# A change to a kernel

A Trainium2 kernel in raw Bass. Each change is traced through the code before it is run; then its result is given, and at the end why.

## The inputs

The reference program's inputs, by name, type and shape:

~~~text
L0_attn_z: float32 [4, 1024, 128]
L0_attn_ln_scale: float32 [128]
L0_attn_ln_bias: float32 [128]
L0_attn_w_qkv: float32 [128, 384]
L0_attn_w_proj: float32 [128, 128]
L0_attn_b_proj: float32 [128]
L0_ffn_W_r: float32 [128, 128]
L0_ffn_W_k: float32 [128, 128]
L0_ffn_W_v: float32 [128, 128]
L0_ffn_mu_r: float32 [128]
L0_ffn_mu_k: float32 [128]
L1_attn_W_attn: float32 [128, 384]
L1_attn_W_proj: float32 [128, 128]
L1_ffn_Wg: float32 [8, 128]
L1_ffn_W1: float32 [8, 128, 512]
L1_ffn_b1: float32 [8, 512]
L1_ffn_W2: float32 [8, 512, 128]
L1_ffn_b2: float32 [8, 128]
~~~

## The kernel

This version passes the check below. Parts that the changes do not touch are left out, as marked.

~~~python
import concourse.bass as bass
from concourse import mybir
from contextlib import ExitStack
F32 = mybir.dt.float32
BF16 = mybir.dt.bfloat16
I32 = mybir.dt.int32
ALU = mybir.AluOpType
ACT = mybir.ActivationFunctionType
AX = mybir.AxisListType
P = 128
B, T, D, H, HD = 4, 1024, 128, 16, 8
NT = B * T // P
TB = T // P
EPS = 1e-5
ATT_SCALE = float(HD) ** -0.5
NPART = 3
ROWS = NPART * NPART * HD
KROWS = 96
HQ = 4
QUADS = B * H // HQ
LM = 64
PAIRS = H // 2
NPAIR = B * PAIRS
# ... lines 24 to 29 stand in the diff
class Link:
    def __init__(self, eng, sem, turn=None, per=0, start=0):
        self.eng, self.sem, self.turn, self.per, self.n = eng, sem, turn, per, start
    def __call__(self, ins):
        self.n += 1
        ins.then_inc(self.sem, 1)
        self.eng.wait_ge(self.sem, self.n if self.turn is None else self.turn * self.per + self.n)
    def end(self):
        assert self.n == self.per, self.n
def at(turn, per, k):
    return turn * per + k
def over_last(ap, n):
    return ap.unsqueeze(2).broadcast_to([ap.shape[0], ap.shape[1], n])
class Program:
    pass
def make(nc, ctx, ins):
    g = Program()
    g.nc = nc
    (g.x_in, g.ln_scale, g.ln_bias, g.w_qkv, g.w_proj, g.b_proj, g.W_r, g.W_k, g.W_v, g.mu_r, g.mu_k,
     g.W_attn, g.W_proj, g.Wg, g.W1, g.b1, g.W2, g.b2, g.out) = ins
    g.sb = lambda name, shape, dt=F32: ctx.enter_context(nc.sbuf_tensor(name, shape, dt))
# ... lines 51 to 64 stand in the diff
    g.wproj0 = g.sb("wproj0", [P, P])
    g.wrT = g.sb("wrT", [P, P])
    g.wkT = g.sb("wkT", [P, P])
# ... lines 68 to 70 left out
    g.wgT = g.sb("wgT", [P, E])
    g.b1T = g.sb("b1T", [P, E * HC])
# ... lines 73 to 75 left out
    g.mask4 = g.sb("mask4", [P, 4])
    g.headmask = g.sb("headmask", [P, H])
    g.q_ops = g.dram("q_ops", [QUADS, HQ, ROWS + NPART, T], BF16)
# ... lines 79 to 86 stand in the diff
def setup(g, ctx):
    nc, sem = g.nc, g.sem
    with ExitStack() as mem:
        raw = mem.enter_context(nc.sbuf_tensor("w_raw", [P, 3 * D], F32))
        wrkv = mem.enter_context(nc.sbuf_tensor("wrkv_raw", [P, 3, D], F32))
        wg = mem.enter_context(nc.sbuf_tensor("wg_raw", [E, D], F32))
        b1raw = mem.enter_context(nc.sbuf_tensor("b1_raw", [E * HC, P], F32))
        zeros = mem.enter_context(nc.sbuf_tensor("zeros", [P, NPART * T // 2], F32))
    with nc.Block() as block:
        @block.sync
        def _(sp):
            xin = g.x_in.rearrange("b (n p) d -> p (b n) d", p=P)
            for b in range(B):
                sp.dma_start(g.X[:, b * TB:(b + 1) * TB, :], xin[:, b * TB:(b + 1) * TB, :])\
                  .then_inc(sem("setup_moved"), 16)
            for i, w in enumerate((g.W_r, g.W_k, g.W_v)):
                sp.dma_start(wrkv[:, i, :], w[:, :]).then_inc(sem("w_loaded"), 16)
            sp.dma_start(wg[:, :], g.Wg[:, :]).then_inc(sem("w_loaded"), 16)
            sp.dma_start(b1raw[:, :], g.b1.rearrange("e (c p) -> (e c) p", p=P)).then_inc(sem("w_loaded"), 16)
            sp.dma_start(raw[:, :], g.w_qkv[:, :]).then_inc(sem("w_loaded"), 16)
            sp.dma_start(g.wproj0[:, :], g.w_proj[:, :]).then_inc(sem("setup_moved"), 16)
            sp.dma_start(g.wqkv1[:, :], g.W_attn[:, :]).then_inc(sem("setup_moved"), 16)
            sp.dma_start(g.wproj1[:, :], g.W_proj[:, :]).then_inc(sem("setup_moved"), 16)
            sp.dma_start(g.bproj[:, :], g.b_proj.rearrange("(a n) -> a n", a=1).broadcast_to([P, D]))\
              .then_inc(sem("setup_moved"), 16)
            for i, v in enumerate((g.ln_scale, g.ln_bias, g.mu_r, g.mu_k)):
                sp.dma_start(g.cols[:, i:i + 1], v.rearrange("(p a) -> p a", a=1))\
                  .then_inc(sem("w_loaded"), 16)
            sp.wait_ge(sem("zeros_set"), 1)
            sp.dma_start(g.q_ops.rearrange("q h r t -> (q h) r t")[:, ROWS:ROWS + NPART, :],
                         zeros[0:QUADS * HQ, 0:NPART * T // 2].bitcast(BF16).rearrange("p (r t) -> p r t", r=NPART))\
              .then_inc(sem("setup_moved"), 16)
            sp.wait_ge(sem("setup_moved"), 16 * (B + 4 + 1))
        @block.gpsimd
        def _(pool):
            link = Link(pool, sem("pool_step"))
            link(nc.gpsimd.memset(g.ident[:, :], 0.0))
            nc.gpsimd.affine_select(out=g.ident[:, :], in_=g.ident[:, :], compare_op=ALU.not_equal, fill=1.0,
                                    base=0, pattern=[[-1, P]], channel_multiplier=1).then_inc(sem("ident_set"), 1)
            link(nc.gpsimd.memset(g.headmask[:, :], float(LM) / T))
            link(nc.gpsimd.affine_select(out=g.headmask[:, :], in_=g.headmask[:, :], compare_op=ALU.is_ge,
                                         fill=0.0, base=0, pattern=[[-HD, H]], channel_multiplier=1))
            link(nc.gpsimd.affine_select(out=g.headmask[:, :], in_=g.headmask[:, :], compare_op=ALU.is_ge,
                                         fill=0.0, base=HD - 1, pattern=[[HD, H]], channel_multiplier=-1))
            nc.gpsimd.memset(zeros[:, :], 0.0).then_inc(sem("zeros_set"), 1)
            pool.wait_ge(sem("zeros_set"), 1)
            nc.gpsimd.memset(g.eps_pow[:, :], -0.5)
            g.pool_steps = link.n
        @block.vector
        def _(dve):
            dve.wait_ge(sem("zeros_set"), 1)
            link = Link(dve, sem("dve_step"))
            link(nc.vector.reduce_sum(g.mask4[:, :], g.headmask[:, :].rearrange("p (j i) -> p i j", i=4), AX.X))
            nc.vector.tensor_scalar(g.mask4[:, :], g.mask4[:, :], float(T) / LM, None, ALU.mult)
            dve.wait_ge(sem("w_loaded"), 16 * 10)
            for c in range(3):
                nc.vector.tensor_copy(g.wqkv0[:, c, :], raw[:, :].rearrange("p (n c) -> p n c", c=3)[:, :, c])
            nc.vector.tensor_scalar(g.cols[:, 4:6], g.cols[:, 2:4], -1.0, 1.0, ALU.mult, ALU.add)
            dve.wait_ge(sem("wT_ready"), 1)
            for i, dst in enumerate((g.wrT, g.wkT, g.wvT)):
                nc.vector.tensor_copy(dst[:, :], g.ps[:, i * P:(i + 1) * P])
            nc.vector.tensor_copy(g.wgT[:, :], g.ps[:, 3 * P:3 * P + E])
            nc.vector.tensor_copy(g.b1T[:, :], g.bank(1)[:, 0:E * HC])
            g.dve_steps = link.n
        @block.tensor
        def _(pe):
            pe.wait_ge(sem("ident_set"), 1)
            pe.wait_ge(sem("w_loaded"), 16 * 10)
            for i in range(3):
                nc.tensor.transpose(g.ps[:, i * P:(i + 1) * P], wrkv[:, i, :], g.ident[:, :])
            nc.tensor.transpose(g.ps[:, 3 * P:3 * P + E], wg[:, :], g.ident[0:E, 0:E])
            nc.tensor.transpose(g.bank(1)[:, 0:E * HC], b1raw[:, :], g.ident[0:E * HC, 0:E * HC])\
              .then_inc(sem("wT_ready"), 1)
# ... lines 160 to 162 left out
        last = nc.tensor.matmul(dst[:, t * n:(t + 1) * n], lhs[:, t * P:(t + 1) * P], rhs, start=True, stop=True)
# ... lines 164 to 166 left out
        last = nc.tensor.matmul(dst[:, j * BANK:(j + 1) * BANK], lhs, rhs[:, j * BANK:(j + 1) * BANK],
                                start=True, stop=True)
# ... lines 169 to 178 left out
def layer0_inputs(g):
    nc, sem = g.nc, g.sem
    with ExitStack() as mem:
        sb = lambda name, shape, dt=F32: mem.enter_context(nc.sbuf_tensor(name, shape, dt))
# ... lines 183 to 200 left out
        sg = sb("a_sg", [P, T])
# ... lines 202 to 210 left out
    with nc.Block() as block:
        @block.vector
        def _(dve):
            def norm(n, part, before=True):
                link = Link(dve, sem("a_norm"), n, NORM_LINKS, (0, 3, 5, 7)[part])
# ... lines 216 to 220 left out
                elif part == 1:
                    link(nc.vector.tensor_tensor(sq[:, :, :], xc[:, :, :], xc[:, :, :], ALU.mult))
                    link(nc.vector.reduce_sum(ss8, sq[:, :, :], AX.X))
                    nc.vector.tensor_scalar(v8, ss8, 1.0 / D, EPS, ALU.mult, ALU.add).then_inc(sem("a_var"), 1)
                elif part == 2:
# ... lines 226 to 233 left out
                    nc.vector.tensor_scalar(v28, t8, 1.0 / D, EPS, ALU.mult, ALU.add).then_inc(sem("a_var"), 1)
# ... lines 235 to 239 left out
            def batch(b, before, more):
                link = Link(dve, sem("a_dve"), b, 2)
                dve.wait_ge(sem("a_xnT"), at(b, 1, 1))
                for j, dst in enumerate((xrT, xkT)):
                    link(nc.vector.tensor_scalar(tmp[:, :], xnT[:, 0:T], g.cols[:, 4 + j:5 + j], None, ALU.mult))
                    nc.vector.scalar_tensor_tensor(dst[:, :], xnT[:, 1:T + 1], g.cols[:, 2 + j:3 + j], tmp[:, :],
                                                   ALU.mult, ALU.add).then_inc(sem("a_shifted"), 1)
# ... lines 247 to 283 left out
        def _(pool):
            nc.gpsimd.memset(vs[:, :, :, HD:2 * HD], 1.0).then_inc(sem("a_const"), 1)
            with pool.Fori(0, B) as b:
                pool.wait_ge(sem("a_var"), at(b, 2, 1))
                nc.gpsimd.tensor_tensor(rstd8, v8, g.eps_pow[:, :], ALU.pow).then_inc(sem("a_rstd"), 1)
                pool.wait_ge(sem("a_var"), at(b, 2, 2))
                nc.gpsimd.tensor_tensor(r28, v28, g.eps_pow[:, :], ALU.pow).then_inc(sem("a_rstd"), 1)
                pool.wait_ge(sem("a_xn"), at(b, 1, 1))
                nc.gpsimd.tensor_tensor(g.XN[:, bass.ds(b * TB, TB), :], xnb[:, :, :],
                                        g.bproj[:, :].unsqueeze(1).broadcast_to([P, TB, D]), ALU.add)\
                  .then_inc(sem("a_xn_kept"), 1)
        @block.scalar
        def _(act):
            def batch(b, before, more):
                act.wait_ge(sem("a_T_ps"), at(b, 2, 1))
                act.activation(xnT[:, 1:T + 1], D0, ACT.Copy).then_inc(sem("a_xnT"), 1)
# ... lines 300 to 302 left out
                for j, src in enumerate((D2, D3)):
# ... lines 304 to 306 left out
                    act.activation(part[j][0][:, :], src, ACT.Copy).then_inc(sem("a_part1"), 1)
                if before:
                    act.wait_ge(sem("a_stored1"), b * (16 * 2 * NPART))
                for j in range(2):
                    act.wait_ge(sem("a_res"), at(b, 2, j + 1))
                    act.activation(part[j][1][:, :], res[j][:, :], ACT.Copy).then_inc(sem("a_part2"), 1)
# ... lines 313 to 317 left out
                act.activation(vs[:, :, :, 0:HD].rearrange("p h n d -> p n h d"),
                               D0.rearrange("p (n h d) -> p n h d", h=H, d=HD), ACT.Copy).then_inc(sem("a_vs"), 1)
                act.wait_ge(sem("a_r"), at(b, 1, 1))
                act.activation(rg[:, :], D1, ACT.Sigmoid).then_inc(sem("a_sigr"), 1)
                act.wait_ge(sem("a_prod"), at(b, 1, 1))
                act.activation(sg[:, :], pr[:, :], ACT.Sigmoid).then_inc(sem("a_sigp"), 1)
            all_batches(act, batch)
        @block.tensor
        def _(pe):
# ... lines 327 to 354 left out
        def _(sp):
            def batch(b, before, more):
                for i in range(NPART):
                    sp.wait_ge(sem(f"a_part{i + 1}"), at(b, 2, 2))
                    for j, ops in enumerate((g.q_ops, g.k_ops)):
                        for m in range(NPART):
                            r = NPART * i + m if j == 0 else NPART * m + i
                            dst = ops[bass.ds(b * (H // HQ), H // HQ), :, r * HD:(r + 1) * HD, :]
                            sp.dma_start(dst.rearrange("q h d t -> (q h) d t"), part[j][i][:, :])\
                              .then_inc(sem(f"a_stored{i}"), 16)
                sp.wait_ge(sem("a_vs"), at(b, 1, 1))
                sp.wait_ge(sem("a_const"), 2)
                sp.dma_start(g.v_ops[bass.ds(b * (H // HQ), H // HQ), :, :, :].rearrange("q p h n -> p q h n"),
                             vs[:, :, :, :].rearrange("p (q h) n c -> p q h (n c)", q=H // HQ))\
                  .then_inc(sem("a_v_stored"), 16)
            all_batches(sp, batch)
            for i in range(NPART):
                sp.wait_ge(sem(f"a_stored{i}"), 16 * 2 * NPART * B)
            sp.wait_ge(sem("a_v_stored"), 16 * B)
SLOTS = 3
UNITS = 32
GROUPS = UNITS // 2
MAXES = 64
ITEMS = MAXES + 1
LATE = 4
# ... lines 380 to 385 stand in the diff
        sb = lambda name, shape, dt=F32: mem.enter_context(nc.sbuf_tensor(name, shape, dt))
        q = [sb(f"b_q{c}", [KROWS, HQ, T], BF16) for c in range(SLOTS)]
        k = [sb(f"b_k{c}", [KROWS, HQ, T], BF16) for c in range(SLOTS)]
        v = [sb(f"b_v{c}", [P, HQ * P + 2 * HD]) for c in range(SLOTS)]
        ex = sb("b_exp_ring", [P, E_RING, 2, BANK])
        acc = sb("b_acc", [P, 2, BANK])
        mx = sb("b_mx", [P, MAXES])
        m = sb("b_m", [P, HQ * TB])
# ... lines 394 to 400 stand in the diff
    last_quad = lambda j, c: isinstance(j, int) and j * SLOTS + c == QUADS - 1
    beyond = lambda j, c: isinstance(j, int) and j * SLOTS + c >= QUADS
    through = lambda u: ITEMS + (u + 1 + LEAD) * ITEMS // UNITS
# ... lines 404 to 414 left out
    with nc.Block() as block:
        @block.vector
        def _(dve):
# ... lines 418 to 421 left out
            nc.vector.memset(credit[:, 4:5], 0.0).then_inc(sem("b_exp_done"), 2)
            def item(j, n, c, block):
# ... lines 424 to 426 left out
                if block is not None:
                    if (n % ITEMS, block) == (LATE + 1, LATE) and isinstance(j, int) and j * SLOTS + c == 0:
                        nc.vector.memset(credit[:, 5:6], 0.0).then_inc(sem("b_max_done"), 1)
# ... lines 430 to 441 left out
                link = Link(dve, sem("b_dve"), j, 3 * SLOTS, 3 * c)
# ... lines 443 to 457 left out
        def _(act):
            def evacuate(j, half):
# ... lines 460 to 462 left out
                act.activation(acc[:, s, :], AV, ACT.Copy).then_inc(sem("b_acc"), 1)
            def quad(j, c, carry, flush):
                for u in range(UNITS):
# ... lines 466 to 469 left out
                    act.activation(ex[:, n % E_RING, :, :], g.bank(b, 2).rearrange("p (h t) -> p h t", h=2),
                                   ACT.Exp, scale=ATT_SCALE).then_inc(sem("b_exp_done"), 1)
# ... lines 472 to 483 left out
        def _(pe):
# ... lines 485 to 512 left out
            def quad(j, c, carry, flush):
                s = c % SLOTS
                for u in range(UNITS):
                    n = UNITS * c + u
                    half, kb, pair = u // 16, u // 2 % TB, u % 2
# ... lines 518 to 539 left out
            with pe.Fori(0, LOOPED) as j:
# ... lines 541 to 544 left out
        @block.gpsimd
        def _(pool):
            nc.gpsimd.memset(credit[:, 0:1], 0.0).then_inc(sem("b_av"), 3)
            nc.gpsimd.memset(credit[:, 1:2], 0.0).then_inc(sem("b_acc"), 1)
# ... lines 549 to 554 stand in the diff
                one = bass.ds(quad, 1)
                sp.dma_start(q[c][0:ROWS + NPART, :, :], g.q_ops[one, :, :, :].rearrange("a h r t -> (a r) h t"))\
                  .then_inc(sem(f"b_loaded{c}"), 16)
                sp.dma_start(k[c][0:ROWS, :, :], g.k_ops[one, :, :, :].rearrange("a h r t -> (a r) h t"))\
# ... lines 559 to 561 left out
            def store_maxima(j, c):
                n = ITEMS * (c + 1) + (1 if last_quad(j, c) else LATE + 1)
                sp.wait_ge(sem("b_max_done"), j * (SLOTS * ITEMS) + n)
                for i in range(NPART):
                    dst = q[c % SLOTS][ROWS + i:ROWS + i + 1, :, :].rearrange("r h (t x) -> r (h t) x", x=P)
                    sp.dma_start(dst, neg[:, i, :]).then_inc(sem("b_m_loaded"), 16)
            def store_half(j, c, half):
                sp.wait_ge(sem("b_acc"), val(j, 2, c, half + 1 + 1))
                for h in range(HQ):
                    dst = g.av_out[bass.ds(j * SLOTS + c, 1), h, :, half * BANK:(half + 1) * BANK]
                    sp.dma_start(dst.rearrange("a r t -> (a r) t"), acc[32 * h:32 * h + 2 * HD, half, :])\
# ... lines 573 to 583 left out
                load(c, c)
                if c == 0:
                    sp.wait_ge(sem("b_loaded0"), 16 * 3)
# ... lines 587 to 595 stand in the diff
            for c in range(SLOTS + 1):
# ... lines 597 to 603 stand in the diff
    nc, sem = g.nc, g.sem
    g.LG = g.sb("logits", [P, NT, E])
    g.KS = g.sb("k_softmax", [P, NPAIR, LM])
# ... lines 607 to 609 left out
    g.CW = g.sb("choice_weight", [P, TOPK, NT])
    g.gates = g.sb("r_gates", [P, NT, E])
    g.gx = g.sb("r_gx", [P, NT, E])
    g.oh = g.sb("r_onehot", [P, TOPK, NT, E])
    g.rsum = g.sb("r_sum", [P, NT])
    g.fold = g.sb("r_fold", [P, TOPK * NT, 6])
    g.idx = g.sb("r_idx", [P, TOPK, NT])
    g.upper = g.sb("r_upper", [P, P])
    g.ones = g.sb("r_ones", [P, P])
    g.iint = g.sb("r_iota_int", [P, E + TOPK * NT], I32)
    g.iof = g.sb("r_iota", [P, E + TOPK * NT])
    with ExitStack() as mem:
        sb = lambda name, shape, dt=F32: mem.enter_context(nc.sbuf_tensor(name, shape, dt))
# ... lines 623 to 646 left out
        credit = sb("c_credit", [P, 2])
# ... lines 648 to 654 left out
    with nc.Block() as block:
        @block.vector
        def _(dve):
            def router(part):
                link = Link(dve, sem("dve_step"), start=g.dve_steps)
# ... lines 660 to 689 left out
            def norm(n, part):
                mine = bass.ds(n * TB, TB)
                link = Link(dve, sem("c_norm"), n, NORM_LINKS, (0, 0, 1, 4, 5, 6)[part])
                if part == 0:
                    dve.wait_ge(sem("c_s"), at(n, 1, 1))
                    nc.vector.tensor_tensor(t1[:, :, :], tiles(D0), g.XN[:, mine, :], ALU.add).then_inc(sem("c_t1"), 1)
                    dve.wait_ge(sem("c_t1"), at(n, 1, 1))
                if part == 1:
# ... lines 698 to 700 left out
                    nc.vector.tensor_tensor(xb[:, :, :], g.X[:, mine, :], t1[:, :, :], ALU.add).then_inc(sem("c_x"), 1)
# ... lines 702 to 708 left out
                if part == 4:
                    link(nc.vector.reduce_sum(ss8, t1[:, :, :], AX.X))
                    nc.vector.tensor_scalar(v8, ss8, 1.0 / D, EPS, ALU.mult, ALU.add).then_inc(sem("c_var"), 1)
# ... lines 712 to 718 left out
            def batch(b, more):
                link = Link(dve, sem("c_dve"), b, 6)
# ... lines 721 to 729 left out
                nc.vector.tensor_scalar(kl[:, :], ksums, float(LM) / T, None, ALU.mult).then_inc(sem("c_landmarks"), 1)
                dve.wait_ge(sem("c_K_ps"), at(b, 1, 1))
                link(nc.vector.reduce_max(kmx, KPS, AX.X))
                nc.vector.tensor_tensor(kx[:, :, :], KPS, over_last(kmx, LM), ALU.subtract).then_inc(sem("c_kx"), 1)
                for p in range(PAIRS):
                    dve.wait_ge(sem("c_n_ps"), at(b, PAIRS, p + 1))
                    nc.vector.reduce_max(nm[:, p:p + 1], (D1, D2)[p % 2], AX.X, negate=True).then_inc(sem("c_nm"), 1)
                    if p == 0:
# ... lines 738 to 740 left out
                        nc.vector.tensor_tensor(g.KS[:, bass.ds(b * PAIRS, PAIRS), :], ke[:, :, :],
                                                over_last(krec, LM), ALU.mult).then_inc(sem("c_K"), 1)
                        dve.wait_ge(sem("c_zeroed"), 2)
                        for i in range(2):
                            half = slice(LM * i, LM * i + LM)
                            nc.vector.tensor_tensor(g.KB[half, bass.ds(b * PAIRS, PAIRS), half], ke[half, :, :],
                                                    over_last(krec[half, :], LM), ALU.mult).then_inc(sem("c_K"), 1)
# ... lines 748 to 757 left out
                for r in range(2):
                    for i in range(2):
                        half = slice(LM * i, LM * i + LM)
                        src = g.bank(1)[half, r * P:(r + 1) * P].rearrange("p (j c) -> p j c", j=4)
                        c = (2 * r + i) * HD
                        dst = g.NV[half, bass.ds(b * PAIRS, PAIRS), :].rearrange("p (j r) d -> p j r d", r=2)
# ... lines 764 to 779 left out
        def _(pool):
            nc.gpsimd.memset(credit[:, 0:1], 0.0).then_inc(sem("c_q_kept"), 16)
            nc.gpsimd.memset(credit[:, 1:2], 0.0).then_inc(sem("c_nv_kept"), 4)
            def rstd(n):
                pool.wait_ge(sem("c_var"), at(n, 1, 1))
                nc.gpsimd.tensor_tensor(rstd8, v8, g.eps_pow[:, :], ALU.pow).then_inc(sem("c_rstd"), 1)
            rstd(0)
            nc.gpsimd.memset(g.KB[:, :, :], 0.0).then_inc(sem("c_zeroed"), 1)
            nc.gpsimd.memset(g.NV[:, NPAIR:, :], 0.0).then_inc(sem("c_zeroed"), 1)
            link = Link(pool, sem("pool_step"), start=g.pool_steps)
            link(nc.gpsimd.memset(g.upper[:, :], 1.0))
            link(nc.gpsimd.affine_select(out=g.upper[:, :], in_=g.upper[:, :], compare_op=ALU.is_gt, fill=0.0,
                                         base=0, pattern=[[1, P]], channel_multiplier=-1))
            nc.gpsimd.memset(g.ones[:, :], 1.0)
            nc.gpsimd.iota(g.iint[:, 0:E], pattern=[[1, E]], base=-E, channel_multiplier=0)
            link(nc.gpsimd.iota(g.iint[:, E:], pattern=[[P, TOPK * NT]], base=E * CAP, channel_multiplier=1))
            nc.gpsimd.tensor_copy(g.iof[:, :], g.iint[:, :]).then_inc(sem("r_iota"), 1)
            with pool.Fori(1, B) as n:
                rstd(n)
            g.pool_steps = link.n
        @block.scalar
        def _(act):
            def keep_x(n):
                act.wait_ge(sem("c_x"), at(n, 1, 1))
                act.activation(g.X[:, bass.ds(n * TB, TB), :], xb[:, :, :], ACT.Copy).then_inc(sem("c_x_kept"), 1)
            def keep_xn(n):
                act.wait_ge(sem("c_xn"), at(n, 1, 1))
                act.activation(g.XN[:, bass.ds(n * TB, TB), :], xnb[:, :, :], ACT.Copy).then_inc(sem("c_xn_kept"), 1)
            def batch(b, more):
                act.wait_ge(sem("c_xT_ps"), at(b, 1, 1))
                act.activation(xT[:, :], D0, ACT.Copy).then_inc(sem("c_xT"), 1)
                act.wait_ge(sem("c_q_ps"), at(b, 1, 1))
                act.wait_ge(sem("c_q_kept"), at(b, 16, 16))
                act.activation(qT[:, :], D1, ACT.Copy).then_inc(sem("c_qT"), 1)
                act.wait_ge(sem("c_k_ps"), at(b, 1, 1))
                act.activation(kT[:, :], D2, ACT.Copy).then_inc(sem("c_kT"), 1)
                act.wait_ge(sem("c_v_ps"), at(b, 1, 1))
                act.activation(v1[:, :, :], tiles(D3), ACT.Copy).then_inc(sem("c_v"), 1)
# ... lines 818 to 822 left out
                def transposed_out(p):
                    act.wait_ge(sem("c_enT_ps"), at(b, PAIRS, p + 1))
                    act.activation(enT[:, :, p * P:(p + 1) * P], tiles(D3), ACT.Copy).then_inc(sem("c_enT"), 1)
# ... lines 826 to 847 left out
        def _(pe):
# ... lines 849 to 911 left out
        def _(sp):
            def load(b):
# ... lines 914 to 916 left out
                src = g.recs[bass.ds(b, 1), :, :].rearrange("a h t -> (a h) t").unsqueeze(1).broadcast_to([H, HD, T])
                sp.dma_start(den[:, :], src).then_inc(sem("c_av"), 16)
# ... lines 919 to 923 left out
            for i, (lo, hi) in enumerate(parts):
                for b in range(lo, hi):
                    src = g.av_out[b * 4:b * 4 + 4, :, HD, :].rearrange("q h (c t) -> (q h) c t", t=P)
                    sp.dma_start(dens[:, b, :], src).then_inc(sem(f"c_dens{i}"), 16)
# ... lines 928 to 944 left out
def inverse_and_routing(g):
    nc, sem = g.nc, g.sem
    g.WM = g.sb("w_landmark", [P, NPAIR, 32])
    g.ROW = g.sb("row_taken", [P, TOPK * NT], I32)
    g.rows_out = g.sb("row_sent", [P, TOPK * NT], I32)
    kb = g.KB
    with ExitStack() as mem:
        sb = lambda name, shape, dt=F32: mem.enter_context(nc.sbuf_tensor(name, shape, dt))
        A = sb("i_a", [P, NPAIR, P])
        X = sb("i_x", [P, NPAIR, P])
# ... lines 955 to 968 left out
    with nc.Block() as block:
        @block.gpsimd
        def _(pool):
            link = Link(pool, sem("pool_step"), start=g.pool_steps)
# ... lines 973 to 976 left out
            while s < TOPK * NT:
                link(nc.gpsimd.tensor_tensor(tot[:, c, s:, :], tot[:, a, s:, :], tot[:, a, :TOPK * NT - s, :], ALU.add))
# ... lines 979 to 981 left out
            link(nc.gpsimd.tensor_tensor(tot[:, c, :, :], tot[:, 3, :, :], tot[:, a, :, :], ALU.add))
# ... lines 983 to 985 left out
            flat = lambda ap: ap.rearrange("p k n -> p (k n)")
            fold(link, nc, g.fold, cnt, tot[:, c, :, :], ALU.add)
            link(nc.gpsimd.tensor_scalar(within, cnt, float(CAP), None, ALU.is_lt))
            link(nc.gpsimd.tensor_tensor(flat(g.CW[:, :, :]), flat(g.CW[:, :, :]), within, ALU.mult))
            link(nc.gpsimd.tensor_scalar(start, flat(g.idx[:, :, :]), float(E), float(CAP), ALU.add, ALU.mult))
            link(nc.gpsimd.tensor_tensor(w1, start, cnt, ALU.add))
            link(nc.gpsimd.tensor_tensor(w1, w1, g.iof[:, E:], ALU.subtract))
            link(nc.gpsimd.tensor_tensor(w1, w1, within, ALU.mult))
            link(nc.gpsimd.tensor_tensor(w1, w1, g.iof[:, E:], ALU.add))
            link(nc.gpsimd.tensor_copy(g.rows_out[:, :], w1))
            link(nc.gpsimd.tensor_scalar(w2, cnt, float(CAP - 1), None, ALU.min))
# ... lines 997 to 1006 stand in the diff
            nc.vector.memset(twin[:, :], 0.0).then_inc(sem("i_twin"), 1)
            dve.wait_ge(sem("i_twin"), 1)
            for half in halves:
# ... lines 1010 to 1015 left out
            link = Link(dve, sem("dve_step"), start=g.dve_steps)
            dve.wait_ge(sem("i_colsum"), 1)
            link(nc.vector.reduce_max(den[:, :], g.bank(0, 4).rearrange("p (n c) -> p n c", c=LM), AX.X))
            nc.vector.reciprocal(den[:, :], den[:, :]).then_inc(sem("i_den"), 1)
            dve.wait_ge(sem("i_den"), 1)
            nc.vector.tensor_tensor(AQ[:, :, LM:P], eye2[:, :].unsqueeze(1).broadcast_to([P, NPAIR, LM]),
                                    over_last(den[:, :], LM), ALU.mult).then_inc(sem("i_den"), 1)
            for n in range(NG):
                dve.wait_ge(sem("i_gram"), n + 1)
                nc.vector.tensor_tensor(grp(A, n), bankg(n), over_last(den[:, n * GR:(n + 1) * GR], P), ALU.mult)\
# ... lines 1026 to 1043 left out
        def _(act):
# ... lines 1045 to 1057 left out
            with act.Fori(0, ITERS) as it:
                for n in range(NG):
                    act.wait_ge(sem("i_mm"), at(it, MM0, 2 * NG + n + 1))
                    act.activation(grp(AQ, n), bankg(n), ACT.Copy, scale=0.25).then_inc(sem("i_act"), 1)
# ... lines 1062 to 1070 left out
            act.activation(z[:, 0:NPAIR, :], firsts, ACT.Copy).then_inc(sem("i_z_out"), 1)
# ... lines 1072 to 1075 left out
            for r in range(2):
                for i, half in enumerate(halves):
                    c = 16 * r + HD * i
                    act.activation(wm[half, :, r, c:c + HD], w[half, :, r, :], ACT.Copy).then_inc(sem("i_wm"), 1)
        @block.tensor
        def _(pe):
# ... lines 1082 to 1131 left out
def layer1_attention(g):
    nc, sem = g.nc, g.sem
    QS = 4
    with ExitStack() as mem:
        sb = lambda name, shape, dt=F32: mem.enter_context(nc.sbuf_tensor(name, shape, dt))
# ... lines 1137 to 1157 left out
    with nc.Block() as block:
        @block.sync
        def _(sp):
            def load(b, t):
                if not (isinstance(b, int) and b == 0 and t < QS):
                    sp.wait_ge(sem("f_scores"), cnt(b, t - QS))
                sp.dma_start(qs[:, t % QS, :], g.q1_keep[bass.ds(b, 1), :, t * P:(t + 1) * P]
                             .rearrange("a p t -> (a p) t")).then_inc(sem(f"f_q{t % QS}"), 16)
            turns(sp, lambda b, t, own, before: load(b, t), 0)
        @block.vector
        def _(dve):
# ... lines 1169 to 1177 left out
            def step(b, t, own, before):
                if own:
                    s = t % 2
                    ps = g.bank(2 * s, 2).rearrange("p (h n) -> p h n", n=LM)
                    dve.wait_ge(sem("f_scores"), cnt(b, t))
                    nc.vector.reduce_max(mh[:, s, :], ps, AX.X).then_inc(sem("f_max"), 1)
# ... lines 1184 to 1198 left out
        def _(act):
# ... lines 1200 to 1226 left out
            for t in range(AFTER_P):
                if t < AFTER_T:
                    step(B, t, False, TB)
                else:
                    n = t - AFTER_P
                    act.wait_ge(sem("f_s"), cnt(B, n))
                    act.activation(g.G[:, B * TB + n, :], OUT, ACT.Copy).then_inc(sem("f_out"), 1)
        @block.tensor
        def _(pe):
            pe.wait_ge(sem("f_klm"), B)
            pe.wait_ge(sem("f_sums"), 5)
            def step(b, t, own, before):
# ... lines 1239 to 1246 left out
                if before >= AFTER_T and (own or t < AFTER_T):
# ... lines 1248 to 1251 left out
                    for p in range(PAIRS):
                        last = nc.tensor.transpose(g.ps[:, 4 * BANK + p * P:4 * BANK + (p + 1) * P],
# ... lines 1254 to 1256 left out
                if before >= AFTER_Y and (own or t < AFTER_Y):
# ... lines 1258 to 1260 left out
                    if before >= AFTER_Y + 1:
                        pe.wait_ge(sem("f_yT"), cnt(b, n - 1))
                    for dst, by in ((NUM, lambda p: wm[:, n % QS, p, :]), (DEN, lambda p: sums[:, p % 2, :])):
                        for r in range(2):
                            for j in range(4):
                                last = nc.tensor.matmul(dst[32 * j:32 * j + 32, :], by(2 * j + r),
                                                        lT[:, n % 2, 2 * j + r, :], start=(r == 0), stop=(r == 1))
                    last.then_inc(sem("f_y"), 1)
                if before >= AFTER_P:
                    n = t - AFTER_P
                    pe.wait_ge(sem("f_yT"), cnt(b, n))
                    if before >= AFTER_P + 1:
                        pe.wait_ge(sem("f_out"), cnt(b, n - 1))
# ... lines 1274 to 1287 stand in the diff
        b2 = [sb(f"e_b2{c}", [P, D]) for c in range(2)]
# ... lines 1289 to 1295 stand in the diff
    rows = lambda t: P if t < XT - 1 else LASTROWS
    with nc.Block() as block:
        @block.sync
        def _(sp):
            def load(j, c):
                one = bass.ds(j * 2 + c, 1)
                flat = lambda ap: ap.rearrange("a p n -> (a p) n")
                first = (j * 2 + c) * CAP
                s = f"e_loaded{c}"
                sp.dma_start(xe[c][:, 0:XT - 1, :],
                             g.x_disp[bass.ds(first, (XT - 1) * P), :].rearrange("(t p) d -> p t d", p=P))\
                  .then_inc(sem(s), 16)
                sp.dma_start(xe[c][0:LASTROWS, XT - 1, :], g.x_disp[bass.ds(first + (XT - 1) * P, LASTROWS), :])\
                  .then_inc(sem(s), 16)
                sp.dma_start(w1[c][:, :], flat(g.W1[one, :, :])).then_inc(sem(s), 16)
# ... lines 1311 to 1339 stand in the diff
                        n = 4 if i < 2 else 1
                        r = P if i < 2 else LASTROWS
                        w = n * P if i < 2 else LASTROWS
# ... lines 1343 to 1349 stand in the diff
                        dve.wait_ge(sem("e_y_ps"), ex(j, 3, c, i + 1))
                        nc.vector.tensor_tensor(y[c][0:r, 4 * i:4 * i + n, :],
                                                g.ps[0:r, (6 + i % 2) * BANK:(6 + i % 2) * BANK + n * P]
# ... lines 1353 to 1358 stand in the diff
                for c in range(2):
                    act.wait_ge(sem("e_b1"), ex(j, 1, c, 1))
                    for i in range(HC):
                        for m, (lo, hi) in enumerate(CHUNKS):
                            n = i * NCH + m
                            act.wait_ge(sem("e_h_ps"), ex(j, HC * NCH, c, n + 1))
                            act.activation(hT[c][:, i, lo:hi], g.ps[:, (3 + n % 3) * BANK:(3 + n % 3) * BANK + hi - lo],
                                           ACT.Gelu, bias=b1[c][:, i:i + 1]).then_inc(sem("e_h"), 1)
        @block.tensor
        def _(pe):
            with pe.Fori(0, E // 2) as j:
# ... lines 1370 to 1376 stand in the diff
                    pe.wait_ge(sem("e_xT"), ex(j, 3, c, 3))
                    for i in range(HC):
                        for m, (lo, hi) in enumerate(CHUNKS):
                            n = i * NCH + m
                            if n >= 3:
                                pe.wait_ge(sem("e_h"), ex(j, HC * NCH, c, n - 2))
                            nc.tensor.matmul(g.ps[:, (3 + n % 3) * BANK:(3 + n % 3) * BANK + hi - lo],
                                             w1[c][:, i * P:(i + 1) * P], xT[:, lo:hi], start=True, stop=True)\
                              .then_inc(sem("e_h_ps"), 1)
                    pe.wait_ge(sem("e_h"), ex(j, HC * NCH, c, HC * NCH))
                    for t in range(XT):
                        r = rows(t)
                        if t == 2 * 4:
                            pe.wait_ge(sem("e_y"), ex(j, 3, c, 1))
                        col = (6 + t // 4 % 2) * BANK + t % 4 * P
                        for i in range(HC):
                            last = nc.tensor.matmul(g.ps[0:r, col:col + D], hT[c][:, i, t * P:t * P + r], w2[c][:, i, :],
                                                    start=(i == 0), stop=(i == HC - 1))
                        if t % 4 == 3 or t == XT - 1:
                            last.then_inc(sem("e_y_ps"), 1)
                    pe.wait_ge(sem("e_y"), ex(j, 3, c, 3))
def combine(g):
    nc, sem = g.nc, g.sem
    with ExitStack() as mem:
        sb = lambda name, shape, dt=F32: mem.enter_context(nc.sbuf_tensor(name, shape, dt))
# ... lines 1402 to 1444 stand in the diff
                sp.dma_start(dst[:, s, :], g.X[:, s, :]).then_inc(sem("out_stored"), 16)
            sp.wait_ge(sem("out_stored"), 16 * B)
def two_layers(nc, *ins):
    with ExitStack() as ctx:
        g = make(nc, ctx, ins)
# ... lines 1450 to 1455 stand in the diff
        experts(g)
        combine(g)
_INS = ['L0_attn_z', 'L0_attn_ln_scale', 'L0_attn_ln_bias', 'L0_attn_w_qkv', 'L0_attn_w_proj', 'L0_attn_b_proj',
# ... lines 1459 to 1461 left out
def kernel(**inputs):
# ... lines 1463 to 1468 left out
    for name in _INS:
        a = _np.ascontiguousarray(inputs[name])
        arrays[f"in_{name}_dram"] = a
        args.append(nc.dram_tensor(f"in_{name}_dram", a.shape, _mybir.dt.from_np(a.dtype), kind="ExternalInput").ap())
    for i, (shape, dtype) in enumerate(_OUTS):
        dt = _mybir.dt.from_np(_np.dtype(dtype))
        args.append(nc.dram_tensor(f"out_{i}_dram", shape, dt, kind="ExternalOutput").ap())
# ... lines 1476 to 1479 left out
~~~

## The check

Each version is built for the chip and then run in the instruction-level simulator with its race detector on. The run must end, and the outputs must be finite and agree with the reference within bounds. A version can fail by a data race, a semaphore race, a deadlock, NaN or inf, wrong values, a read of memory that it has not written, or a refusal by the build. The simulator fills memory that was never written with NaN and refuses most reads of bytes that still belong to an earlier tile.

## Change 1, to the kernel above

~~~diff
--- before.py
+++ after.py
@@ -24,6 +24,8 @@
 E, TOPK = 8, 2
 CAP = int(round(TOPK * B * T * 1.05 / E))
 ENTRIES = TOPK * B * T
+XT = -(-CAP // P)
+LASTROWS = CAP - (XT - 1) * P
 HID = 512
 HC = HID // P
 BANK = 512
@@ -51,14 +53,23 @@
     sems = {}
     def sem(name):
         if name not in sems:
-            sems[name] = ctx.enter_context(nc.semaphore(name))
+            sems[name] = nc.alloc_semaphore(name=name)
         return sems[name]
-    g.sem = sem
+    cleared = []
+    def clear(eng, prefix):
+        for name in [n for n in sems if n.startswith(prefix)]:
+            eng.sem_clear(sems[name])
+            cleared.append(sems.pop(name))
+    def release():
+        while cleared:
+            nc.release_semaphore(cleared.pop())
+    g.sem, g.clear, g.release = sem, clear, release
     g.dram = lambda name, shape, dt=F32: nc.dram_tensor(name, shape, dt, kind="Internal").ap()
     g.ps = ctx.enter_context(nc.psum_tensor("psum", [P, 8 * BANK], F32))
     g.bank = lambda k, n=1: g.ps[:, k * BANK:(k + n) * BANK]
     g.X = g.sb("x_res", [P, NT, D])
-    g.XN = g.sb("x_norm", [P, NT, D])
+    g.XNW = g.sb("x_norm", [P, NT, D + 1])
+    g.XN = g.XNW[:, :, 0:D]
     g.G = g.sb("gate_or_attn", [P, NT, D])
     g.ident = g.sb("ident", [P, P])
     g.wqkv0 = g.sb("wqkv0", [P, 3, P])
@@ -79,8 +90,8 @@
     g.k_ops = g.dram("k_ops", [QUADS, HQ, ROWS, T], BF16)
     g.v_ops = g.dram("v_ops", [QUADS, P, HQ, TB * 2 * HD])
     g.av_out = g.dram("av_out", [QUADS, HQ, 2 * HD, T])
-    g.x_disp = g.dram("x_disp", [E * CAP + ENTRIES, D])
-    g.y_exp = g.dram("y_exp", [E * CAP, D])
+    g.x_disp = g.dram("x_disp", [E * CAP + ENTRIES, D + 1])
+    g.y_tok = g.dram("y_tok", [ENTRIES + 2 * XT * P, D])
     g.recs = g.dram("recs", [B, H, T])
     g.q1_keep = g.dram("q1_keep", [B, P, T])
     return g
@@ -380,6 +391,7 @@
 LEAD = 8
 MAX_BANKS = 3
 E_RING = 6
+DISP_ROW = CAP * (D + 1) // 5
 def layer0_attention(g):
     nc, sem = g.nc, g.sem
     with ExitStack() as mem:
@@ -394,7 +406,7 @@
         credit = sb("b_credit", [P, 6])
         neg_rest = sb("b_neg_rest", [HQ * TB, P])
         neg = sb("b_neg", [HQ * TB, NPART, P], BF16)
-        zeros = sb("b_zeros", [E * 5, 2048])
+        zeros = sb("b_zeros", [P, 2048])
     AV = g.bank(3)
     LOOPED = QUADS // SLOTS - 1
     val = lambda j, per, c, n: j * (SLOTS * per) + (c * per + n)
@@ -549,6 +561,7 @@
             for s in range(2):
                 nc.gpsimd.memset(credit[:, 2 + s:3 + s], 0.0).then_inc(sem(f"b_stored{s}"), 16 * HQ)
             nc.gpsimd.memset(zeros[:, :], 0.0).then_inc(sem("b_zeros"), 1)
+            g.clear(pool, "a_")
         @block.sync
         def _(sp):
             def load(quad, c):
@@ -587,9 +600,12 @@
             store_maxima(0, 0)
             sp.wait_ge(sem("b_zeros"), 1)
             flat = g.x_disp[0:E * CAP, :].rearrange("(q r) d -> q (r d)", q=E * 5)
-            for i in range(0, CAP * D // 5, 2048):
-                n = min(2048, CAP * D // 5 - i)
-                sp.dma_start(flat[:, i:i + n], zeros[:, 0:n]).then_inc(sem("disp_zeroed"), 16)
+            for i in range(0, DISP_ROW, 2048):
+                n = min(2048, DISP_ROW - i)
+                sp.dma_start(flat[:, i:i + n], zeros[0:E * 5, 0:n]).then_inc(sem("disp_zeroed"), 16)
+            flat = g.y_tok[0:ENTRIES, :].rearrange("(q r) d -> q (r d)", q=P)
+            for i in range(0, ENTRIES * D // P, 2048):
+                sp.dma_start(flat[:, i:i + 2048], zeros[:, :]).then_inc(sem("disp_zeroed"), 16)
             with sp.Fori(0, LOOPED) as j:
                 for c in range(SLOTS):
                     quad(j, c)
@@ -597,7 +613,7 @@
                 quad(LOOPED, c)
             for s in range(2):
                 sp.wait_ge(sem(f"b_stored{s}"), 16 * HQ * (QUADS + 1))
-            sp.wait_ge(sem("disp_zeroed"), 16 * -(-(CAP * D // 5) // 2048))
+            sp.wait_ge(sem("disp_zeroed"), 16 * (-(-DISP_ROW // 2048) + ENTRIES * D // P // 2048))
 def heads_of(ap, mask, n):
     return ap.unsqueeze(1).broadcast_to([P, H, n]), over_last(mask, n)
 def layer0_outputs(g):
@@ -997,10 +1013,14 @@
             link(nc.gpsimd.tensor_tensor(w2, w2, start, ALU.add))
             link(nc.gpsimd.tensor_copy(g.ROW[:, :], w2))
             for k in range(TOPK):
+                if k:
+                    pool.wait_ge(sem("dispatched"), 16 * k * NT)
+                link(nc.gpsimd.tensor_scalar(g.XNW[:, :, D:D + 1], g.iof[:, E + k * NT:E + (k + 1) * NT].unsqueeze(2),
+                                             float(1 - E * CAP), None, ALU.add))
                 for t in range(NT):
                     n = k * NT + t
                     pool.indirect_dma_start(g.x_disp[:, :], bass.IndirectOffsetOnAxis(g.rows_out[:, n:n + 1], 0),
-                                            g.XN[:, t, :], None).then_inc(sem("dispatched"), 16)
+                                            g.XNW[:, t, :], None).then_inc(sem("dispatched"), 16)
             pool.wait_ge(sem("dispatched"), 16 * TOPK * NT)
         @block.vector
         def _(dve):
@@ -1274,14 +1294,12 @@
                     nc.tensor.matmul(OUT, yT[:, n % 2, :], g.wproj1[:, :], start=True, stop=True)\
                       .then_inc(sem("f_s"), 1)
             turns(pe, step, AFTER_P)
-XT = -(-CAP // P)
-LASTROWS = CAP - (XT - 1) * P
 CHUNKS = [(i * CAP // 3, (i + 1) * CAP // 3) for i in range(3)]
 def experts(g):
     nc, sem = g.nc, g.sem
     with ExitStack() as mem:
         sb = lambda name, shape, dt=F32: mem.enter_context(nc.sbuf_tensor(name, shape, dt))
-        xe = [sb(f"e_x{c}", [P, XT, D]) for c in range(2)]
+        xe = [sb(f"e_x{c}", [P, XT, D + 1]) for c in range(2)]
         w1 = [sb(f"e_w1{c}", [P, HID]) for c in range(2)]
         w2 = [sb(f"e_w2{c}", [P, HC, D]) for c in range(2)]
         b1 = [sb(f"e_b1{c}", [P, HC]) for c in range(2)]
@@ -1289,7 +1307,10 @@
         xT = sb("e_xT", [P, CAP])
         hT = [sb(f"e_hT{c}", [P, HC, CAP]) for c in range(2)]
         y = [sb(f"e_y{c}", [P, XT, D]) for c in range(2)]
-        credit = sb("e_credit", [P, 2])
+        unused = sb("e_unused", [P, 2, XT])
+        free = sb("e_free", [P, 2, XT])
+        dest = [sb(f"e_dest{c}", [P, XT], I32) for c in range(2)]
+    SENT = 16 * XT
     NCH = len(CHUNKS)
     LOADS = 16 * 5
     ex = lambda j, per, c, n: j * (2 * per) + (c * per + n)
@@ -1311,29 +1332,33 @@
                 sp.dma_start(w2[c][:, :, :], g.W2[one, :, :].rearrange("a (c p) d -> (a p) c d", p=P))\
                   .then_inc(sem(s), 16)
                 sp.dma_start(b2[c][:, :], g.b2[one, :].broadcast_to([P, D])).then_inc(sem(s), 16)
-            def store(j, c):
-                sp.wait_ge(sem("e_y"), ex(j, 3, c, 3))
-                first = (j * 2 + c) * CAP
-                sp.dma_start(g.y_exp[bass.ds(first, (XT - 1) * P), :].rearrange("(t p) d -> p t d", p=P),
-                             y[c][:, 0:XT - 1, :]).then_inc(sem(f"e_stored{c}"), 16)
-                sp.dma_start(g.y_exp[bass.ds(first + (XT - 1) * P, LASTROWS), :], y[c][0:LASTROWS, XT - 1, :])\
-                  .then_inc(sem(f"e_stored{c}"), 16)
             for c in range(2):
+                sp.wait_ge(sem("e_set"), c + 1)
                 load(0, c)
             with sp.Fori(0, E // 2 - 1) as j:
                 for c in range(2):
-                    store(j, c)
+                    sp.wait_ge(sem("e_y"), ex(j, 3, c, 3))
                     load(j + 1, c)
-            for c in range(2):
-                store(E // 2 - 1, c)
-                sp.wait_ge(sem(f"e_stored{c}"), 32 * (E // 2 + 1))
         @block.gpsimd
         def _(pool):
             for c in range(2):
-                nc.gpsimd.memset(credit[:, c:c + 1], 0.0).then_inc(sem(f"e_stored{c}"), 32)
+                nc.gpsimd.memset(xe[c][:, XT - 1, :], 0.0).then_inc(sem("e_set"), 1)
+            nc.gpsimd.tensor_scalar(unused[:, :, :], g.iof[:, E:E + 2 * XT].rearrange("p (c t) -> p c t", c=2),
+                                    float(ENTRIES + 1 - E * CAP), None, ALU.add).then_inc(sem("e_unused"), 1)
+            for j in range(E // 2):
+                for c in range(2):
+                    pool.wait_ge(sem("e_dest"), ex(j, 1, c, 1))
+                    for t in range(XT):
+                        if t % 4 == 0:
+                            pool.wait_ge(sem("e_y"), ex(j, 3, c, t // 4 + 1))
+                        r = rows(t)
+                        pool.indirect_dma_start(g.y_tok[:, :], bass.IndirectOffsetOnAxis(dest[c][0:r, t:t + 1], 0),
+                                                y[c][0:r, t, :], None).then_inc(sem(f"e_sent{c}"), 16)
+            for c in range(2):
+                pool.wait_ge(sem(f"e_sent{c}"), SENT * (E // 2))
         @block.vector
         def _(dve):
-            with dve.Fori(0, E // 2) as j:
+            def pair(j, before):
                 for c in range(2):
                     nc.vector.tensor_copy(b1[c][:, :], g.b1T[:, bass.ds((j * 2 + c) * HC, HC)]).then_inc(sem("e_b1"), 1)
                     for i in range(3):
@@ -1343,7 +1368,15 @@
                         dve.wait_ge(sem("e_xT_ps"), ex(j, 3, c, i + 1))
                         nc.vector.tensor_copy(xT[:, i * BANK:i * BANK + w], g.ps[:, i * BANK:i * BANK + w])\
                           .then_inc(sem("e_xT"), 1)
-                    dve.wait_ge(sem(f"e_stored{c}"), j * 32 + 32)
+                    if before:
+                        dve.wait_ge(sem(f"e_sent{c}"), j * SENT)
+                    dve.wait_ge(sem(f"e_loaded{c}"), j * LOADS + LOADS)
+                    sent = xe[c][:, :, D]
+                    nc.vector.scalar_tensor_tensor(free[:, c, :], sent, 0.0, unused[:, c, :], ALU.is_equal, ALU.mult)\
+                      .then_inc(sem("e_free"), 1)
+                    dve.wait_ge(sem("e_free"), ex(j, 1, c, 1))
+                    nc.vector.scalar_tensor_tensor(dest[c][:, :], sent, -1.0, free[:, c, :], ALU.add, ALU.add)\
+                      .then_inc(sem("e_dest"), 1)
                     for i in range(3):
                         n = 4 if i < 2 else 1
                         r = P if i < 2 else LASTROWS
@@ -1353,6 +1386,10 @@
                                                 .rearrange("p (n c) -> p n c", c=P),
                                                 b2[c][0:r, :].unsqueeze(1).broadcast_to([r, n, D]), ALU.add)\
                           .then_inc(sem("e_y"), 1)
+            dve.wait_ge(sem("e_unused"), 1)
+            pair(0, False)
+            with dve.Fori(1, E // 2) as j:
+                pair(j, True)
         @block.scalar
         def _(act):
             with act.Fori(0, E // 2) as j:
@@ -1370,7 +1407,7 @@
                 for c in range(2):
                     pe.wait_ge(sem(f"e_loaded{c}"), j * LOADS + LOADS)
                     for t in range(XT):
-                        last = nc.tensor.transpose(g.ps[:, t * P:t * P + rows(t)], xe[c][0:rows(t), t, :],
+                        last = nc.tensor.transpose(g.ps[:, t * P:t * P + rows(t)], xe[c][0:rows(t), t, 0:D],
                                                    g.ident[0:rows(t), 0:rows(t)])
                         if t % 4 == 3 or t == XT - 1:
                             last.then_inc(sem("e_xT_ps"), 1)
@@ -1402,43 +1439,53 @@
         yk = sb("g_y", [P, TOPK, NT, D])
         f = sb("g_f", [P, NT, D])
         sg = sb("g_sg", [P, NT, D])
+        fg = sb("g_fg", [P, NT, D])
     with nc.Block() as block:
         @block.gpsimd
         def _(pool):
-            for t in range(NT):
-                for k in range(TOPK):
-                    n = k * NT + t
-                    pool.indirect_dma_start(yk[:, k, t, :], None, g.y_exp[:, :],
-                                            bass.IndirectOffsetOnAxis(g.ROW[:, n:n + 1], 0))\
-                        .then_inc(sem(f"g_gathered{t // TB}"), 16)
+            for b in range(B):
+                s = slice(b * TB, (b + 1) * TB)
+                pool.wait_ge(sem("g_f"), (b + 1) * TB)
+                nc.gpsimd.tensor_tensor(fg[:, s, :], f[:, s, :], g.G[:, s, :], ALU.mult).then_inc(sem("g_fg"), 1)
         @block.vector
         def _(dve):
-            link = Link(dve, sem("dve_step"), start=g.dve_steps)
             def finish(b):
                 s = slice(b * TB, (b + 1) * TB)
                 dve.wait_ge(sem("g_sg"), b + 1)
-                link(nc.vector.tensor_tensor(f[:, s, :], f[:, s, :], sg[:, s, :], ALU.mult))
-                link(nc.vector.tensor_tensor(f[:, s, :], f[:, s, :], g.G[:, s, :], ALU.mult))
-                nc.vector.tensor_tensor(g.X[:, s, :], g.X[:, s, :], f[:, s, :], ALU.add).then_inc(sem("g_x"), 1)
+                dve.wait_ge(sem("g_fg"), b + 1)
+                nc.vector.tensor_tensor(fg[:, s, :], fg[:, s, :], sg[:, s, :], ALU.mult).then_inc(sem("g_step"), 1)
+                dve.wait_ge(sem("g_step"), b + 1)
+                nc.vector.tensor_tensor(g.X[:, s, :], g.X[:, s, :], fg[:, s, :], ALU.add).then_inc(sem("g_x"), 1)
             for b in range(B):
-                s = slice(b * TB, (b + 1) * TB)
-                dve.wait_ge(sem(f"g_gathered{b}"), 16 * TOPK * TB)
-                for k in range(TOPK):
-                    link(nc.vector.tensor_tensor(yk[:, k, s, :], yk[:, k, s, :], over_last(g.CW[:, k, s], D), ALU.mult))
-                nc.vector.tensor_tensor(f[:, s, :], yk[:, 0, s, :], yk[:, 1, s, :], ALU.add).then_inc(sem("g_f"), 1)
-                dve.wait_ge(sem("g_f"), b + 1)
+                for t in range(b * TB, (b + 1) * TB):
+                    dve.wait_ge(sem("g_first"), t + 1)
+                    nc.vector.scalar_tensor_tensor(f[:, t, :], yk[:, 1, t, :], g.CW[:, 1, t:t + 1], yk[:, 0, t, :],
+                                                   ALU.mult, ALU.add).then_inc(sem("g_f"), 1)
                 if b >= 1:
                     finish(b - 1)
             finish(B - 1)
         @block.scalar
         def _(act):
+            def gate(b):
+                s = slice(b * TB, (b + 1) * TB)
+                act.wait_ge(sem("g_f"), (b + 1) * TB)
+                act.activation(sg[:, s, :], f[:, s, :], ACT.Sigmoid).then_inc(sem("g_sg"), 1)
+            for b in range(B):
+                act.wait_ge(sem(f"g_loaded{b}"), 16 * TOPK)
+                for t in range(b * TB, (b + 1) * TB):
+                    act.activation(yk[:, 0, t, :], yk[:, 0, t, :], ACT.Copy, scale=g.CW[:, 0, t:t + 1])\
+                       .then_inc(sem("g_first"), 1)
+                if b >= 1:
+                    gate(b - 1)
+            gate(B - 1)
+        @block.sync
+        def _(sp):
+            src = g.y_tok[0:ENTRIES, :].rearrange("(k n p) d -> p k n d", p=P, k=TOPK)
+            dst = g.out.rearrange("b (n p) d -> p (b n) d", p=P)
             for b in range(B):
                 s = slice(b * TB, (b + 1) * TB)
-                act.wait_ge(sem("g_f"), b + 1)
-                act.activation(sg[:, s, :], f[:, s, :], ACT.Sigmoid).then_inc(sem("g_sg"), 1)
-        @block.sync
-        def _(sp):
-            dst = g.out.rearrange("b (n p) d -> p (b n) d", p=P)
+                for k in range(TOPK):
+                    sp.dma_start(yk[:, k, s, :], src[:, k, s, :]).then_inc(sem(f"g_loaded{b}"), 16)
             for b in range(B):
                 s = slice(b * TB, (b + 1) * TB)
                 sp.wait_ge(sem("g_x"), b + 1)
@@ -1450,6 +1497,7 @@
         setup(g, ctx)
         layer0_inputs(g)
         layer0_attention(g)
+        g.release()
         layer0_outputs(g)
         inverse_and_routing(g)
         layer1_attention(g)
~~~

### Trace

1. Hunks in order.
- XT and LASTROWS move to the top.
- Semaphores come from `alloc_semaphore`, with `clear` and `release`.
- `x_norm` widens to D+1, and `g.XN` becomes a view of it.
- `x_disp` rows widen to D+1. `y_exp` becomes `y_tok` with ENTRIES + 2·XT·P rows.
- Attention: `zeros` gets 128 partitions, Pool clears `a_` semaphores, and `x_disp` and `y_tok` are zeroed.
- Dispatch: column D gets an entry number.
- Experts: `xe` is wider; `unused`, `free`, `dest` are new; Pool scatters to `y_tok`; the `e_stored` waits go.
- Combine: plain loads, a scale on ACT, a fused add on DVE, a product on Pool, new `fg`.
- `g.release()` follows attention.

2. Constants: CAP = round(1075.2) = 1075, XT = 9, LASTROWS = 1075 − 1024 = 51, E·CAP = 8600, ENTRIES = 8192. The names are now defined before `make` uses them.

3. Does clearing `a_` race with an increment or a late user? `g.clear(pool, "a_")` stands in the Block after `layer0_inputs`. There SP waits the full `a_stored{i}` and `a_v_stored` counts before its Block ends. The printed `a_` names belong to the inputs phase. The physical semaphores return only at `g.release()`, after the attention Block, so new names begin at zero. Whether an unprinted line uses an `a_` name later is not shown. The phases already hand buffers over at Block ends, and the clear uses the same boundary.

4. Zeroing. DISP_ROW = 1075·129/5 = 27735, and 215 rows of 129 are 27735, so the (r d) view matches. Chunks: 13·2048 = 26624, and the fourteenth takes 1111. `y_tok[0:8192]` as 128 groups gives 64·128 = 8192 columns, four chunks. The wait is 16·(14 + 4), equal to the issued increments. Both sources lie inside the memset tile and follow `b_zeros`. Column D of every unfilled expert row is therefore 0. The count closes.

5. Entry number. `g.iof[:, E+m]` holds 8600 + 128m + p, from the iota base, pattern and channel multiplier. Adding 1 − 8600 gives 128m + p + 1. For k=0, t=0, p=0 it is 1; for k=1, t=31, p=127 it is 8192. Output and input are both [128, 32, 1]. `link` waits for completion before the scatters. Could k=1 overwrite column D under k=0's DMAs? `pool.wait_ge(sem("dispatched"), 16 * k * NT)` waits for 512, all 32 of them. The columns 0:D that other readers use are different bytes.

6. Loads in experts. `xe[c][:, 0:8, :]` and the source view are both 129 wide; the tail is 51 rows. Five DMAs still match LOADS = 80. Who writes rows 51..127 of tile 8, which `sent = xe[c][:, :, D]` reads? Pool's memset of `xe[c][:, XT - 1, :]`, followed by `e_set`, on which SP waits c+1 before the load. DVE waits `e_loaded{c}`, so it sees the memset as well. Later loads leave those rows zero.

7. Destination values. `unused` covers iof columns 8..25, giving 8193 + 128m + p, m = 9c + t. For sent = 0 the result is −1 + 8193 + 128m + p; the largest is 8192 + 17·128 + 127 = 10495, within 10496 rows. For sent = s the first operation gives 0 and the destination is s − 1. These are integers below 2^24, exact in fp32. `e_free` orders `free` before its read, as the Trainium skill's Vector engine page demands for a same-engine read-after-write. The `e_free` count ex(j,1,c,1) is 2j+c+1: 1, 2, then 7, 8 at j=3.

8. Do experts collide in the spare rows? c=0 and c=1 have disjoint rows, and tiles t have disjoint rows. Expert (j,c) reuses the rows of (j−1,c): DVE first waits `e_sent{c}` ≥ 144j. At j=1 this is all nine earlier DMAs, at j=3 it is 432. Only then does it write `dest[c]`, on which Pool waits. A later scatter cannot add to the count before that wait, so partial completions cannot be mistaken. This same wait protects `y[c]` from overwrite and replaces `e_stored`.

9. Pool's `e_y` waits: t=0, 4, 8 wait group 1, 2, 3, holding tiles 0–3, 4–7, 8. DVE emits exactly three `e_y` increments per expert. Is there a cycle? DVE at (j,c) needs the sends of (j−1,c), which need its `e_y`, already issued, and `e_dest`, earlier still. No cycle.

10. Removed stores and `load(j + 1, c)`: SP still waits `ex(j, 3, c, 3)`. DVE's reads of column D and of b2, and PE's reads of xe and w2, all precede that third `e_y`. The DVE wait for `e_loaded` at 80(j+1) is passed before the next load can increment it. Peeling `pair(0, False)` passes plain integers; the loop runs j=1..3.

11. Transposes read `0:D`, and the outputs end at column 1075, inside banks 0–2 as before.

12. Combine. Final waits of 576 on both `e_sent` precede the loads. Row (k·32+n)·128+p is the entry number of step 5. Dropped entries keep zero rows, and their CW was multiplied by `within`, so zero enters rather than NaN. ACT waits 32 on `g_loaded{b}`, covering both k. It scales yk[0] by a [128,1] scalar, which the ScalarE page allows. DVE waits `g_first` t+1 and forms yk1·CW1 + yk0, gaining the yk[1] load order through ACT.

13. Gate chain: Pool and ACT wait `g_f` 8, 16, 24, 32, then produce `fg` and `sg` separately. `finish(b)` waits both, multiplies, waits `g_step` b+1, then adds to X. At b=1 ACT gives `g_first` 9..16 before `gate(0)`, so DVE reaches `g_f` 16 and `finish(0)` finds its inputs. The last trip reaches `g_step` 4. Products and sum equal the old formula.

14. Space. Combine's own tiles are 32 + 16 + 16 + 16 = 80 KiB, new part 16 KiB. Visible persistent tiles are around 100 KiB, leaving margin. Persistent growth from XNW is 128 bytes. Whether an omitted line flattens the `g.XN` view or peaks elsewhere is not printed.

15. Forecast: no printed step breaks. The riskiest new access is the repeated scatter into spare `y_tok` rows, closed by `dve.wait_ge(sem(f"e_sent{c}"), j * SENT)`. Remaining doubt rests on the semaphore clear and the detector's view of indirect writes. A pass is expected.

Verdict before the run: it passes the check (chance of passing: 82 in 100).

### Result

The version passed the check. It also gave the right result on a Trainium2 chip.

## Why change 1 passed

A near version failed with a semaphore race:

~~~text
SemaphoreRace: SP (I-6119) increments semaphore 107:disp_zeroed from 0 to 16 but is not ordered after Pool (I-6098), which cleared it: on hardware the increment may land before that and be discarded.
~~~

From that version to this one (the hunks that bear on the fault; 5 others are left out):

~~~diff
--- before.py
+++ after.py
@@ -56,7 +56,13 @@
             sems[name] = nc.alloc_semaphore(name=name)
         return sems[name]
-    def retire(prefix):
-        nc.clear_and_free_semaphores([sems.pop(name) for name in list(sems) if name.startswith(prefix)])
-    g.sem, g.retire = sem, retire
+    cleared = []
+    def clear(eng, prefix):
+        for name in [n for n in sems if n.startswith(prefix)]:
+            eng.sem_clear(sems[name])
+            cleared.append(sems.pop(name))
+    def release():
+        while cleared:
+            nc.release_semaphore(cleared.pop())
+    g.sem, g.clear, g.release = sem, clear, release
     g.dram = lambda name, shape, dt=F32: nc.dram_tensor(name, shape, dt, kind="Internal").ap()
     g.ps = ctx.enter_context(nc.psum_tensor("psum", [P, 8 * BANK], F32))
@@ -556,5 +562,5 @@
                 nc.gpsimd.memset(credit[:, 2 + s:3 + s], 0.0).then_inc(sem(f"b_stored{s}"), 16 * HQ)
             nc.gpsimd.memset(zeros[:, :], 0.0).then_inc(sem("b_zeros"), 1)
-            g.retire("a_")
+            g.clear(pool, "a_")
         @block.sync
         def _(sp):
@@ -1491,4 +1498,5 @@
         layer0_inputs(g)
         layer0_attention(g)
+        g.release()
         layer0_outputs(g)
         inverse_and_routing(g)
~~~

The change could most easily have broken at the recycling of semaphores. In the attention Block, Pool runs `g.clear(pool, "a_")` while SP, with no wait on that clear, increments new names such as `disp_zeroed`. SP does wait for `b_zeros`, but Pool's memset raises it before the clear, so it does not order the clear.

`clear` takes the names out of `sems` but keeps the semaphores in `cleared`. They go back only at `g.release()`, after `layer0_attention(g)`. A name first used later in that Block therefore cannot get a semaphore that Pool is clearing. Later phases get them across the end of the Block.

The near version called `nc.clear_and_free_semaphores(...)` in Pool's code, so the numbers were free while the sync code was still being written. The message names the pair: SP's I-6119 raises 107, `disp_zeroed`, from 0 to 16, unordered after Pool's I-6098, which cleared it. Number 107 was very likely an `a_` semaphore before. The rule comes from the message: an increment under the new name must be ordered after the clear, or it may be discarded. The `e_sent` edits do not touch that pair. The passing run and the chip run show the new order working; the loss itself on a chip was not run.

The trace in hindsight. The forecast was right. Step 3 decided it: "The physical semaphores return only at `g.release()`, after the attention Block". It did not spell out that SP shares the Block with the clear, and step 15 ranked the spare-row scatter first.

Step 12 is false: "Row (k·32+n)·128+p is the entry number of step 5". Step 5's number is 128m + p + 1, so the row is that number less one, as step 7's s − 1 has it. These counts hold on recount: 27735, 1111, 18 chunks, 10495 of 10496 rows, 144, 432, 576.

Step 14's "around 100 KiB" is a guess over left-out tiles. Step 3 left unprinted `a_` uses open. The pass settles space, the clear and the indirect writes for the check.

To carry over. When semaphores are cleared and recycled inside a Block, check when each number becomes available again, and whether every increment under the new name is ordered after the clear on the clearing engine.
